# A change to a kernel

A Trainium2 kernel in raw Bass. Each change is traced through the code before it is run; then its result is given, and at the end why.

## The inputs

From the reference program:

~~~python
kernel_name = 'mk_xattn_seq_d1_seqx_r2_71ac46'
~~~

The reference program's inputs, by name, type and shape:

~~~text
x: float32 [16, 1024, 512]
ctx_1024: float32 [16, 64, 512]
mask_BxSxS2_ik1: int32 [16, 1024, 64]
L0_xattn_Wq: float32 [512, 1024]
L0_xattn_bq: float32 [1024]
L0_xattn_Wk: float32 [512, 1024]
L0_xattn_bk: float32 [1024]
L0_xattn_Wv: float32 [512, 1024]
L0_xattn_bv: float32 [1024]
L0_xattn_Wo: float32 [1024, 512]
L0_xattn_bo: float32 [512]
L0_xattn_gamma: float32 [512]
L0_xattn_beta: float32 [512]
~~~

## The kernel

This version passes the check below. Parts that the changes do not touch are left out, as marked.

~~~python
from contextlib import ExitStack
import concourse.bass as bass
from concourse import mybir
F32 = mybir.dt.float32
F16 = mybir.dt.float16
BF16 = mybir.dt.bfloat16
I32 = mybir.dt.int32
ALU = mybir.AluOpType
ACT = mybir.ActivationFunctionType
AX = mybir.AxisListType
P = 128
B, T, D = 16, 1024, 512
H, DK, NK = 16, 64, 64
HD = H * DK
HK = H * NK
DC = D // P
NP = HD // P
HALF = NK // 2
GB = 2
NG = B // GB
TT = 512
UB = T // TT
UNITS = GB * UB
NU = B * UB
TB = TT // P
KC = GB * NK
GT = NP * DC // 2
UT = NP * GB
QU = 4
FT = GT + UT
SBANKS, GBANKS, OBANKS, RBANKS = 2, 4, 3, 4
EARLY = NP // 2
W_SCALE, CTX_SCALE, X_SCALE = 64.0, 4.0, 4.0
K_SCALE, G_SCALE = 8.0, 16.0
V_SCALE, U_SCALE, P_SCALE = 32.0, 64.0, 1024.0
MASKED = -1.0e30
TINY, LN_EPS = 1e-15, 1e-5
COPIES = 3
WARM_FIRST = 10
WARM = 9
def build(nc, xT, x, ctxT, maskT, wk, wqT, wv, wo, bk, bq, bv, bo, gamma, beta,
          sel_sum_d, sel_bc_d, part_d, eye_d, out):
    scores_d = nc.dram_tensor("scores", (NU - UB, P, NP * TT), F32, kind="Internal").ap()
    u_d = nc.dram_tensor("u_halves", (B, P, NP * 2 * D), F16, kind="Internal").ap()
    with ExitStack() as ctx:
        def sb(name, shape, dt=F32, scope=ctx):
            return scope.enter_context(nc.sbuf_tensor(name, shape, dt))
# ... lines 48 to 54 left out
        ps_both = ctx.enter_context(nc.psum_tensor("ps_both", [P, 512], F32))
# ... lines 56 to 61 left out
def sum_weights(pe, bank, sel_sum, weights, i):
    for q in range(4):
        th, p = q // 2, 4 * (q % 2) + i
        mm = pe.matmul(bank[32 * q:32 * q + 32, 0:TT // 2], sel_sum[:, i // 2, :],
                       weights[:, p, th * TT // 2:(th + 1) * TT // 2],
                       start=(i == 0), stop=(i == 3), skip_group_check=True)
    return mm
def sum_added(pe, bank, sel_sum, added, i):
    for q in range(4):
        th, f = q // 2, 2 * (q % 2) + i
        mm = pe.matmul(bank[32 * q:32 * q + 32, 0:TT // 2], sel_sum[:, i, :],
                       added[:, f, th * TT // 2:(th + 1) * TT // 2],
                       start=(i == 0), stop=(i == 1), skip_group_check=True)
    return mm
def split_product(pe, out, lhs, rhs, first, last):
    (lhs_hi, lhs_lo), (rhs_hi, rhs_lo) = lhs, rhs
    pe.matmul(out, lhs_hi, rhs_hi, start=first, stop=False)
    pe.matmul(out, lhs_hi, rhs_lo, start=False, stop=False)
    return pe.matmul(out, lhs_lo, rhs_hi, start=False, stop=last)
def add_product(pe, out, lhs, rhs):
    (lhs_hi, lhs_lo), (rhs_hi, rhs_lo) = lhs, rhs
    pe.matmul(out, lhs_hi, rhs_hi, start=False, stop=False, skip_group_check=True)
    pe.matmul(out, lhs_hi, rhs_lo, start=False, stop=False, skip_group_check=True)
    return pe.matmul(out, lhs_lo, rhs_hi, start=False, stop=False, skip_group_check=True)
def project_heads(pe, banks, w_hi, w_lo, ctx_hi, ctx_lo, ready, pairs=range(NP)):
    for p in pairs:
        o = banks[p // 4][:, (p % 4) * KC:(p % 4 + 1) * KC]
        cols = slice(p * P, (p + 1) * P)
        for c in range(DC):
            mm = split_product(pe, o, (w_hi[:, c, cols], w_lo[:, c, cols]),
                               (ctx_hi[:, c, :], ctx_lo[:, c, :]), c == 0, c == DC - 1)
        if p % 4 == 3:
            mm.then_inc(ready, 1)
def rows_of(h):
    return slice(h * DK, (h + 1) * DK)
def rows_of_values(p, h):
    return rows_of(1 - h if p >= NP // 2 else h)
def four(p):
    return p // 2, 2 * (p % 2)
def keys_of(h):
    return slice(h * HALF, (h + 1) * HALF)
def fold_head_outputs(pe, banks, v, w, tiles):
    (v_hi, v_lo), (w_hi, w_lo) = v, w
    for two in (0, 2):
        for k, (values, weights) in enumerate(((v_hi, w_hi), (v_hi, w_lo), (v_lo, w_hi))):
            for bank, (p, b) in zip(banks[two:two + 2], tiles[two:two + 2]):
                for h in range(2):
                    rows = rows_of_values(p, h)
                    mm = pe.matmul(bank[rows_of(h), :], values[rows, p, b * NK:(b + 1) * NK], weights[rows, p, :],
                                   start=(k == 0), stop=(k == 2), skip_group_check=True)
    return mm
def scores_phase(nc, xT, ctxT, maskT, wk, wqT, wv, wo, bk, bq, bv, sel_bc_d, scores_d, u_d,
                 s32, sel_bc, score_max, least, key_max, early_max, neg_early, constants, minus_ones,
                 sel_sum, ps_both):
    with ExitStack() as ctx:
        def sb(name, shape, dt=F32):
            return ctx.enter_context(nc.sbuf_tensor(name, shape, dt))
        def sem(name):
            return ctx.enter_context(nc.semaphore(name))
        def bank(name):
            return ctx.enter_context(nc.psum_tensor(name, [P, 512], F32))
# ... lines 123 to 164 left out
        def column(i):
            return (0, 2, 1, 3)[i - 12] if i >= 12 else i % 4
        def chunk(i):
            return weights[i // 4][column(i)]
        def weight_parts(i):
            c, w32_i = column(i), staging(i)
            if i < 4:
                cols = slice(2 * c * P, 2 * (c + 1) * P)
                return wk_hi[:, :, cols], wk_lo[:, :, cols], w32_i.rearrange("r (c n) -> r c n", c=DC)
            if i // 4 == 2:
                return wv_hi[:, c, :], wv_lo[:, c, :], w32_i
            hi, lo = (wq_hi, wq_lo) if i < 8 else (wo_hi, wo_lo)
            return (*(w[:, 2 * c:2 * c + 2, :].rearrange("r p d -> r (p d)") for w in (hi, lo)), w32_i)
        def staging(i):
            if i < 8:
                return s32[:, i // 4, 2 * (i % 4):2 * (i % 4) + 2, :].rearrange("r p t -> r (p t)")
            return w32[:, i % 2, :]
        def w_loaded(i):
            return (w_in[i], 16) if i < 8 else (staged_in[i % 2], 16 * ((i - 8) // 2 + 1))
# ... lines 184 to 186 left out
        def quads(u, first):
            return (quad_behind_first if first else quad_behind)[u]
        def late_folds(first):
            return {1: (2, 3), 2: (4, 5), 4: (6, 7)} if first else {1: (4, 5), 3: (6, 7)}
        early_folds = {3: (0, 1), 5: (2, 3)}
        FIRST_EARLY = 2
        def u_tile(g, q, j):
            return g * FT + GT + QU * q + j, QU * q + j
        def of_folded(g, p, h):
            f, h4 = four(p)[0], four(p)[1] + h
            return g[:, f, :, :, :, keys_of(h4)].rearrange("r c b a k -> r (c b a) k")
        def by_key_halves(f):
            return f[:, :].rearrange("r (m k) -> r m k", k=HALF)
        def u_half(q, j, half):
            return u_out[:, q % 2, j // 2, j % 2, half, :]
# ... lines 202 to 204 left out
            def load_weight(i):
                if i >= 10:
                    sp.wait_ge(w_lo_done, i - 1)
                sp.dma_start(staging(i), chunk(i)).then_inc(w_loaded(i)[0], 16)
            def load_sel():
                sp.wait_ge(w_lo_done, 16)
                sp.dma_start(w32[:, 0, :], sel_bc_d).then_inc(w_loaded(16)[0], 16)
            def load_ctx(g):
                sp.dma_start(ctx32[:, :, :], ctxT[:, :, bass.ds(g * KC, KC)].rearrange("c p k -> p c k"))\
                  .then_inc(ctx_in, 16)
            def load_x(n, b, u):
                sp.wait_ge(x_lo_done, n + 1)
                sp.dma_start(x32[:, u % 2, :, :],
                             xT[bass.ds(b, 1), :, :, (u % 2) * TT:(u % 2 + 1) * TT]
                             .rearrange("a c p t -> p (a c) t")).then_inc(x_in[u % 2], 16)
            def load_mask(n, b, u):
                t0 = (u % UB) * TT
                sp.wait_ge(mask_ready, n + 1)
                for h in range(4):
                    sp.dma_start(mask32[keys_of(h), :, :],
                                 maskT[bass.ds(b, 1), :, t0:t0 + TT].rearrange("a (s k) t -> (a k) s t", s=2))\
                      .then_inc(mask_in, 16)
            def store_scores(n, u):
                sp.wait_ge(s_masked, (n + 2) * NP)
                sp.dma_start(scores_d[bass.ds(n, 1), :, :].rearrange("a p n -> p (a n)"),
                             s32[:, u % 2, :, :].rearrange("r p t -> r (p t)")).then_inc(s_stored[u % 2], 16)
            def store_u(g, q):
                for b in range(GB):
                    sp.wait_ge(f_lo_done, g * FT + GT + QU * q + 2 * (b + 1) + GBANKS)
                    for h in range(2):
                        for half in range(2):
                            f, h4 = four(q)[0], four(q)[1] + h
                            rows = slice(h * NK + half * HALF, h * NK + (half + 1) * HALF)
                            to = u_d[bass.ds(g * GB + b, 1), keys_of(h4), :]\
                                .rearrange("a r (i t n) -> (a r) i t n", i=2, t=NP // 2)[:, :, 2 * f + half, :]
                            sp.dma_start(to, u_out[rows, q % 2, b, :, :, :].rearrange("r p k d -> r p (k d)"))\
                              .then_inc(u_stored[q % 2], 16)
# ... lines 242 to 293 left out
            def project_keys(g):
                pe.wait_ge(ctx_lo_done, g + 1)
                pe.wait_ge(kv32_done, 2 * g * NP)
                project_heads(pe, ps_k, wk_hi, wk_lo, ctx_hi, ctx_lo, kv_summed)
            def keep_up(bank):
                for _ in range(WARM_FIRST):
                    pe.matmul(bank[:, :], ctx_hi[:, 0, :], ctx_hi[:, :, :].rearrange("r c k -> r (c k)"), start=True, stop=True)
# ... lines 301 to 313 left out
            def project_values(g, first):
                pe.wait_ge(c_ready, 2 * g + 1)
                if first:
                    pe.wait_ge(w_lo_done, 12)
                project_heads(pe, ps_k, wv_hi, wv_lo, ctx_hi, ctx_lo, kv_summed)
            def bias(g):
                for p in range(NP):
                    for k, half in enumerate((kv_hi, kv_lo)):
                        for h in range(2):
                            mm = pe.matmul(ps_k[h][:, 2 * p:2 * p + 2], half[rows_of(h), p, :], bq2[rows_of(h), p, :],
                                           start=(k == 0), stop=(k == 1), skip_group_check=True)
                mm.then_inc(c_summed, 1)
# ... lines 326 to 340 left out
            def before_quad(g, q, first):
                if q == 0:
                    pe.wait_ge(kv_hi_done, 2 * g + 2)
                    pe.wait_ge(kv_lo_done, 2 * g + 2)
                if first:
                    pe.wait_ge(w_lo_done, 14 if q < 2 else 16)
                pe.wait_ge(f_lo_done, u_tile(g, q, 0)[0] + QU)
            def fold_o(g, q):
                _, f = u_tile(g, q, 0)
                fold_head_outputs(pe, [ps_f[(f + j) % GBANKS] for j in range(QU)], (kv_hi, kv_lo), (wo_hi, wo_lo),
                                  [(q + j % 2 * (NP // 2), j // 2) for j in range(QU)]).then_inc(f_summed, QU)
# ... lines 352 to 377 left out
            def group(g, first, last):
                for u in range(UNITS):
                    scores(g, u, first, last)
                    if u == 0 and not first:
                        project_values(g, first)
                    if u == 2 and not last:
                        project_keys(g + 1)
# ... lines 385 to 404 left out
        def _(act):
            act.sem_inc(s_out, SBANKS)
            def split_weight(i):
                act.wait_ge(*w_loaded(i))
                hi, _, w = weight_parts(i)
                act.activation(hi, w, ACT.Copy, scale=W_SCALE).then_inc(w_hi_done, 1)
            def split_ctx(g):
                act.wait_ge(ctx_in, 16 * (g + 1))
                if not (isinstance(g, int) and g == 0):
                    act.wait_ge(kv_summed, 4 * g)
                act.activation(ctx_hi[:, :, :], ctx32[:, :, :], ACT.Copy, scale=CTX_SCALE).then_inc(ctx_hi_done, 1)
            def round_x(g, u):
                act.wait_ge(x_in[u % 2], g * (8 * UNITS) + 16 * (u // 2 + 1))
                act.wait_ge(s_summed, (g * UNITS + u + 1) * NP)
                act.activation(x_hi[:, u % 2, :, :], x32[:, u % 2, :, :], ACT.Copy, scale=X_SCALE)\
                   .then_inc(x_hi_done, 1)
            def kv_out(i, half):
                if not (isinstance(i, int) and i == 0):
                    act.wait_ge(kv_lo_done, i)
                for p in range(NP):
                    if p % 4 == 0:
                        act.wait_ge(kv_summed, 2 * i + p // 4 + 1)
                    act.activation(kv32[:, p, :], ps_k[p // 4][:, (p % 4) * KC:(p % 4 + 1) * KC], ACT.Identity,
                                   bias=bkv[:, half, p:p + 1], scale=1 / (W_SCALE * CTX_SCALE)).then_inc(kv32_done, 1)
            def first_keys_out(i):
                act.wait_ge(first_summed, i + 1)
                for j in range(2):
                    p = 2 * i + j
                    act.activation(kv32[:, p, :], ps_k[i % 2][:, j * KC:(j + 1) * KC], ACT.Identity,
                                   bias=bkv[:, 0, p:p + 1], scale=1 / (W_SCALE * CTX_SCALE)).then_inc(kv32_done, 1)
            def round_kv(i, scale):
                act.wait_ge(kv32_done, NP * (i + 1))
                act.activation(kv_hi[:, :, :], kv32[:, :, :], ACT.Copy, scale=scale).then_inc(kv_hi_done, 1)
            def round_g(g, p):
                if p == 0 and not (isinstance(g, int) and g == 0):
                    act.wait_ge(s_summed, (g * UNITS + 1) * NP + EARLY)
                for h in range(2):
                    i = 2 * p + h
                    act.wait_ge(f_summed, g * FT + i + 1)
                    act.activation(of_folded(g_hi, p, h), by_key_halves(ps_f[i % GBANKS]),
                                   ACT.Copy, scale=G_SCALE / (W_SCALE * K_SCALE)).then_inc(f_hi_done, 1)
            def round_u(g, q, first):
                if not (first and q < 2):
                    act.wait_ge(u_stored[q % 2], 4 * 32 * (2 * g + q // 2))
                for j in range(QU):
                    i, f = u_tile(g, q, j)
                    act.wait_ge(f_summed, i + 1)
                    act.activation(u_half(q, j, 0), ps_f[f % GBANKS][:, :], ACT.Copy,
                                   scale=U_SCALE / (W_SCALE * V_SCALE)).then_inc(f_hi_done, 1)
            def copy_sel():
                act.wait_ge(*w_loaded(16))
                act.activation(sel_bc[:, :, :, :].rearrange("r f t k -> r (f t k)"), w32[:, 0, :], ACT.Copy)
            def scores_out(g, u, first, last):
                n = g * UNITS + u
                def values_out():
                    act.wait_ge(f_summed, g * FT + GT)
                    act.wait_ge(c_summed, g + 1)
                    kv_out(2 * g + 1, 1)
# ... lines 463 to 470 left out
                for p in range(NP):
# ... lines 472 to 475 left out
                    act.activation(s32[:, u % 2, p, :], ps_s[p % SBANKS][:, :], ACT.Identity, bias=c_bias[:, p, u // UB:u // UB + 1],
                                   scale=1 / (G_SCALE * X_SCALE)).then_inc(s_out, 1)
                    if first and u == 1 and p == 2:
                        values_out()
# ... lines 480 to 498 left out
            def early_exps(i):
                if i == 0:
                    act.wait_ge(early_done, 1)
                    act.wait_ge(s_masked, NU * NP)
                e = s32[:, 0, :, :].rearrange("r (a b) t -> r a b t", a=2)[:, :, i:i + 1, :]
                act.activation(e, e, ACT.Exp, bias=neg_early[:, 0:1]).then_inc(early_taken, 1)
            def group(g, first, last):
                for u in range(UNITS):
                    scores_out(g, u, first, last)
            split_ctx(0)
            act.wait_ge(small_in, 48)
            act.activation(bq2[:, :, 0], bq32[:, :], ACT.Copy, scale=W_SCALE).then_inc(bq_done, 1)
            for i in range(3):
                split_weight(i)
# ... lines 513 to 530 left out
        def _(dve):
# ... lines 532 to 540 left out
            def split_weight(i):
                dve.wait_ge(w_hi_done, i + 1)
                hi, lo, w = weight_parts(i)
                dve.scalar_tensor_tensor(lo, w, W_SCALE, hi, ALU.mult, ALU.subtract).then_inc(w_lo_done, 1)
            def split_ctx(g):
                dve.wait_ge(ctx_hi_done, g + 1)
                dve.scalar_tensor_tensor(ctx_lo[:, :, :], ctx32[:, :, :], CTX_SCALE, ctx_hi[:, :, :],
                                         ALU.mult, ALU.subtract).then_inc(ctx_lo_done, 1)
            def split_x(g, u):
                dve.wait_ge(x_hi_done, g * UNITS + u + 1)
                dve.scalar_tensor_tensor(x_lo[:, u % 2, :, :], x32[:, u % 2, :, :], X_SCALE, x_hi[:, u % 2, :, :],
                                         ALU.mult, ALU.subtract).then_inc(x_lo_done, 1)
            def split_kv(i, scale):
                dve.wait_ge(kv_hi_done, i + 1)
                dve.scalar_tensor_tensor(kv_lo[:, :, :], kv32[:, :, :], scale, kv_hi[:, :, :],
                                         ALU.mult, ALU.subtract).then_inc(kv_lo_done, 1)
            def split_g(g, p):
                for h in range(2):
                    i = 2 * p + h
                    dve.wait_ge(f_hi_done, g * FT + i + 1)
                    dve.scalar_tensor_tensor(of_folded(g_lo, p, h), by_key_halves(ps_f[i % GBANKS]),
                                             G_SCALE / (W_SCALE * K_SCALE), of_folded(g_hi, p, h),
                                             ALU.mult, ALU.subtract).then_inc(f_lo_done, 1)
            def split_u(g, q):
                for j in range(QU):
                    i, f = u_tile(g, q, j)
                    dve.wait_ge(f_hi_done, i + 1)
                    dve.scalar_tensor_tensor(u_half(q, j, 1), ps_f[f % GBANKS][:, :], U_SCALE / (W_SCALE * V_SCALE),
                                             u_half(q, j, 0), ALU.mult, ALU.subtract).then_inc(f_lo_done, 1)
            def bias(g):
                dve.wait_ge(c_summed, g + 1)
# ... lines 572 to 575 left out
                for h in range(2):
                    parts = ps_k[h][:, 0:2 * NP].rearrange("r (p k) -> r p k", k=2)
                    dve.wait_ge(c_parts_done, 2 * g + h + 1)
                    dve.scalar_tensor_tensor(c_sum[:, h, :], parts[:, :, 1], 1 / (W_SCALE * K_SCALE), c_parts[:, h, :],
                                             ALU.mult, ALU.add).then_inc(c_added, 1)
                dve.wait_ge(c_added, 2 * g + 2)
                bias_of(0)
            def bias_of(b):
                for h4 in range(4):
                    for half in range(2):
                        rows = slice(b * NK + half * HALF, b * NK + (half + 1) * HALF)
                        of_keys = dve.tensor_scalar(c_bias[keys_of(h4), half::2, b], c_sum[rows, h4 % 2, h4 // 2::2],
                                                    1.0, None, ALU.mult)
                of_keys.then_inc(c_ready, 1)
            def mask(g, u):
                n = g * UNITS + u
                dve.wait_ge(mask_in, 64 * (n + 1))
                of_both = mask_add[:, u % 2, :, :].rearrange("r a t -> r (a t)")
                dve.tensor_scalar(of_both, mask32[:, :, :].rearrange("r a t -> r (a t)"), -MASKED, MASKED,
                                  ALU.mult, ALU.add).then_inc(mask_ready, 1)
                dve.wait_ge(mask_ready, n + 2)
                dve.tensor_reduce(mask_min[:, :], of_both, axis=AX.X, op=ALU.min).then_inc(least_steps, 1)
                dve.wait_ge(least_steps, 2 * n + 2)
                dve.tensor_tensor(least[:, :], least[:, :], mask_min[:, :], ALU.min).then_inc(least_steps, 1)
            def raise_max(k, p):
                dve.wait_ge(s_masked, k + NP)
                dve.wait_ge(max_steps, k + 2)
                dve.tensor_tensor(score_max[:, :], score_max[:, :], tile_max[:, (p + 1) % 2:(p + 1) % 2 + 1],
                                  ALU.max).then_inc(max_steps, 1)
            def take_early_max(k):
                dve.wait_ge(least_steps, 2 * NU + 1)
                dve.tensor_scalar(key_max[:, :], least[:, :], -1.0, MASKED, ALU.mult, ALU.add).then_inc(key_max_done, 1)
                dve.wait_ge(key_max_done, 1)
                dve.wait_ge(max_steps, k + 3)
                dve.tensor_tensor(early_max[:, :], score_max[:, :], key_max[:, :], ALU.max).then_inc(early_local, 1)
            def mask_scores(g, u, first, last):
                n = g * UNITS + u
                for p in range(NP):
# ... lines 614 to 627 left out
                    if last and u == UNITS - 1 and p == 2:
                        dve.wait_ge(early_global, 1)
                        dve.tensor_scalar(neg_early[:, :], key_max[:, :], -1.0, None, ALU.mult).then_inc(early_done, 1)
                    dve.tensor_tensor_reduce(s32[:, u % 2, p, :], s32[:, u % 2, p, :], mask_add[:, u % 2, p % 2, :],
                                             1.0, MASKED, ALU.add, ALU.max, tile_max[:, p % 2:p % 2 + 1])\
# ... lines 633 to 652 left out
            def group(g, first, last):
                dve.wait_ge(s_out, g * UNITS * NP + SBANKS)
                bias_of(1)
                for u in range(UNITS):
                    mask_scores(g, u, first, last)
            split_ctx(0)
            dve.wait_ge(bq_done, 1)
            dve.scalar_tensor_tensor(bq2[:, :, 1], bq32[:, :], W_SCALE, bq2[:, :, 0],
                                     ALU.mult, ALU.subtract).then_inc(bq_done, 1)
            for i in range(5):
                split_weight(i)
# ... lines 664 to 673 left out
            raise_max(NU * NP, NP)
            dve.wait_ge(max_steps, NU * NP + 3)
            dve.tensor_tensor(score_max[:, :], score_max[:, :], early_max[:, :], ALU.max).then_inc(all_seen, 1)
        @block.gpsimd
        def _(pool):
            pool.wait_ge(early_local, 1)
            pool.partition_all_reduce(key_max[:, :], early_max[:, :], P, bass.bass_isa.ReduceOp.max)\
                .then_inc(early_global, 1)
def output_phase(nc, x, scores_d, u_d, bo, gamma, beta, out,
                 s32, sel_sum, sel_bc, part, eye, minus_ones, score_max, neg_max, neg_early,
                 ps_sum):
    HT = TT // 2
    with ExitStack() as ctx:
        def sb(name, shape, dt=F32):
            return ctx.enter_context(nc.sbuf_tensor(name, shape, dt))
        def sem(name):
            return ctx.enter_context(nc.semaphore(name))
        def bank(name):
            return ctx.enter_context(nc.psum_tensor(name, [P, 512], F32))
        u2 = sb("u2", [P, 2, NP, 2, D], F16)
        p_hi, p_lo = sb("p_hi", [P, 2, NP, TT], F16), sb("p_lo", [P, 2, NP, TT], F16)
        y32 = sb("y32", [P, UNITS, TB, D])
        gamma_b, beta_b, bo_b = sb("gamma_b", [P, D]), sb("beta_b", [P, D]), sb("bo_b", [P, D])
        max_one = sb("max_one", [1, 1])
        rise, tiny_first = sb("rise", [P, 1]), sb("tiny_first", [P, 1])
        den = sb("den", [P, HT])
        r_hi, r_mid, r_all = sb("r_hi", [P, HT], BF16), sb("r_mid", [P, HT], BF16), sb("r_all", [P, 2, HT], BF16)
        s_more = sb("s_more", [P, 2, NP, TT])
        e_both = sb("e_both", [P, 2, NP // 2, TT])
        stats, mean_var = sb("stats", [P, TB, 6]), sb("mean_var", [P, TB, 2])
        var_eps, rstd, shift = sb("var_eps", [P, TB]), sb("rstd", [P, TB]), sb("shift", [P, TB])
        minus_half, ln_eps = sb("minus_half", [P, 1]), sb("ln_eps", [P, 1])
        less_mean, minus_one = sb("less_mean", [P, TB]), sb("minus_one", [P, 1])
        r32, rest = ps_sum[:, HT:2 * HT], ps_sum[:, 0:HT]
        ps_bc = [bank(f"ps_bc{i}") for i in range(RBANKS)]
        ps_o = [bank(f"ps_o{i}") for i in range(OBANKS)]
        bo_in, affine_in, consts_done = sem("bo_in"), sem("affine_in"), sem("consts_done")
        max_turned, max_found, max_spread, max_done = (sem(n) for n in (
            "max_turned", "max_found", "max_spread", "max_done"))
        rise_done, tiny_done = sem("rise_done"), sem("tiny_done")
        s_in = [sem(f"s_in{i}") for i in range(UNITS)]
        u_in = [sem(f"u_in{i}") for i in range(2)]
        x_in = [sem(f"xres_in{i}") for i in range(UNITS)]
        exp_done, e_added, e_summed = sem("exp_done"), sem("e_added"), sem("e_summed")
        den_done, r_done, r_hi_done = sem("den_done"), sem("r_done"), sem("r_hi_done")
        rest_done, r_mid_done, r_all_done = sem("rest_done"), sem("r_mid_done"), sem("r_all_done")
        r_spread, p_scaled = sem("r_spread"), sem("p_scaled")
        p_hi_done, p_lo_done = sem("p_hi_done"), sem("p_lo_done")
        o_written = sem("o_written")
        o_summed, y_added, mean_done = sem("o_summed"), sem("y_added"), sem("mean_done")
        eps_added, rstd_done, shift_done = sem("eps_added"), sem("rstd_done"), sem("shift_done")
        normed, scaled, shifted, bo_filled = sem("normed"), sem("scaled"), sem("shifted"), sem("bo_filled")
        last_centered, last_shifted = sem("last_centered"), sem("last_shifted")
        y_stored = [sem(f"y_stored{i}") for i in range(UNITS)]
        order = (0, 1, 4, 5, 2, 3, 6, 7)
        def by_tokens(n):
            return isinstance(n, int) and n < 2
        def pieces(n, half):
            if by_tokens(n):
                return [(j, 2 * j, half) for j in (0, 2, 1, 3)]
            return [(j, 4 * (j % 2) + 2 * half, j // 2) for j in range(RBANKS)]
        def piece(n, i):
            return pieces(n, i // RBANKS)[i % RBANKS]
        def of_pairs(a, first, th):
            return a[:, first:first + 2, th * HT:(th + 1) * HT]
        def of_bank(j):
            return ps_bc[j][:, :].rearrange("r (a t) -> r a t", a=2)
        def of_both_tiles(j):
            return ps_bc[j][:, HT:2 * HT].rearrange("r (a t) -> r a t", a=1).to_broadcast([P, 2, HT])
        def o_bank(first, u, t):
            k = u * TB + t
            return ps_o[1 if k == 0 and not first else (k - 1) % OBANKS]
        def o_since(first, u, t):
            return OBANKS if first else {0: 2, 1: 4, 2: 2, 3: 4}.get(u * TB + t, OBANKS)
        def products(first, u):
            if first and u == 0:
                return [(t, p) for p in order for t in range(2)] + [(t, p) for t in range(2, TB) for p in order]
            return [(t, p) for t in range(TB) for p in order]
        OWN_AT = 6
        def spread_at(first, u):
            return ((18, 28), (10, 20), (5, 17))[u] if first and u < 3 else (2, 15)
        def sums_at(first, u):
            return (21, 20, 17)[u] if first and u < 3 else 15
        def scores_of(u):
            return (s32 if u % UNITS < 2 else s_more)[:, u % 2, :, :]
        def tokens(a, b, u):
            t0 = (u % UB) * TT
            return a[bass.ds(b, 1), t0:t0 + TT, :].rearrange("a (n p) d -> p (a n) d", p=P)
        block = ctx.enter_context(nc.Block())
        @block.sync
        def _(sp):
            def load_scores(n, u):
                if not isinstance(n, int) or n >= UNITS:
                    sp.wait_ge(p_scaled, (n - UNITS + 1) * NP)
                sp.dma_start(scores_of(u).rearrange("r p t -> r (p t)"),
                             scores_d[bass.ds(n - UB, 1), :, :].rearrange("a p n -> p (a n)"))\
                  .then_inc(s_in[u % UNITS], 16)
            def load_x(g, u):
                s = u % UNITS
                sp.wait_ge(y_stored[s], 16 * g + 16 * (u // UNITS) + 16)
                sp.dma_start(y32[:, s, :, :], tokens(x, g * GB + u // UB, u)).then_inc(x_in[s], 16)
            def load_u(half, place):
                sp.dma_start(u2[:, half, :, :, :].rearrange("r p k d -> r (p k d)"),
                             u_d[bass.ds(place, 1), :, :].rearrange("a p n -> p (a n)")).then_inc(u_in[half], 16)
            def store_y(g, u):
                sp.wait_ge(shifted, (g * UNITS + u + 1) * TB)
                sp.dma_start(tokens(out, g * GB + u // UB, u % UNITS), y32[:, u % UNITS, :, :])\
                  .then_inc(y_stored[u % UNITS], 16)
            for i in range(UNITS):
                sp.sem_inc(y_stored[i], 16)
            def load_row(to, of):
                return sp.dma_start(to[:, :], of.rearrange("(a d) -> a d", a=1).to_broadcast([P, D]))
            load_row(bo_b, bo).then_inc(bo_in, 16)
            load_u(0, B - 1)
            load_scores(2, 2)
            for to, of in ((gamma_b, gamma), (beta_b, beta)):
                load_row(to, of).then_inc(affine_in, 16)
            load_x(0, 0)
            load_scores(3, 3)
            load_x(0, 1)
            def group(g, first, last):
                for u in range(UNITS):
                    if not last:
                        load_scores((g + 1) * UNITS + u, u)
                    if not (last and u >= UNITS - 2):
                        load_x(g, u + 2)
                    if u % UB == 0 and not (last and u == UB):
                        if not (first and u == 0):
                            sp.wait_ge(o_summed, (g * UNITS + u) * TB + 2 * TB)
                        load_u(1 - u // UB, g * GB + u // UB)
                    if not (first and u == 0):
                        store_y(g, u - 1)
# ... lines 806 to 813 left out
            for i in range(UNITS - 1):
                sp.wait_ge(y_stored[i], 16 + 16 * NG)
            sp.wait_ge(y_stored[UNITS - 1], 16 + 16 * (NG - 1 + TB))
        @block.tensor
        def _(pe):
            pe.sem_inc(o_summed, 2 * TB)
            pe.sem_inc(e_summed, 1)
            def sums(n, u):
# ... lines 822 to 828 left out
                else:
                    for i in range(2):
                        pe.wait_ge(e_added, 4 * n + 2 * i - 10)
                        mm = sum_added(pe, ps_sum, sel_sum, e_both[:, u % 2, :, :], i)
                mm.then_inc(e_summed, 1)
            def spread(n, s, half):
                if half == 0:
                    pe.wait_ge(r_all_done, n + 1)
                pe.wait_ge(p_lo_done, n * NP + half * RBANKS + RBANKS)
                of = pieces(n, half)
                for side_by_side in ((of[0:2], of[2:4]) if by_tokens(n) else (of,)):
                    for j, tile, th in side_by_side:
                        rows = slice(32 * (2 * th + tile // 4), 32 * (2 * th + tile // 4) + 32)
                        mm = pe.matmul(ps_bc[j][:, HT:2 * HT], sel_bc[rows, tile // 2, th, :], r_all[rows, s, :],
                                       start=True, stop=True, skip_group_check=True)
                    mm.then_inc(r_spread, len(side_by_side))
            def unit(g, u, first, last):
                n, s, b = g * UNITS + u, u % 2, u // UB
                more, more2 = not (last and u == UNITS - 1), not (last and u >= UNITS - 2)
                if u % UB == 0:
                    pe.wait_ge(u_in[b], 16 * g + 16)
                for k, (t, p) in enumerate(products(first, u)):
                    if p == 0:
                        pe.wait_ge(bo_filled, n * TB + t + 1)
                    if first and u == 0 and k == OWN_AT:
                        spread(0, 0, 1)
                    if more and k in spread_at(first, u):
                        spread(n + 1, 1 - s, spread_at(first, u).index(k))
                    if more2 and k == sums_at(first, u):
                        sums(n + 2, u + 2)
                    if by_tokens(n):
                        if t % 2 == 0 and p % 2 == 0:
                            pe.wait_ge(p_lo_done, n * NP + RBANKS + 2 * t + order.index(p) // 2 + 1)
                    elif t == 0 and p == 0:
                        pe.wait_ge(p_lo_done, n * NP + RBANKS + NP)
                    cols = slice(t * P, (t + 1) * P)
                    mm = add_product(pe, o_bank(first, u, t)[:, :], (p_hi[:, s, p, cols], p_lo[:, s, p, cols]),
                                     (u2[:, b, p, 0, :], u2[:, b, p, 1, :]))
                    if p == NP - 1:
                        mm.then_inc(o_summed, 1)
            def group(g, first, last):
                for u in range(UNITS):
                    unit(g, u, first, last)
            def write_once(o):
                pe.matmul(o[:, :], sel_bc[:, 0, 0, :], sel_bc[:, 0:2, :, :].rearrange("r p t k -> r (p t k)"),
                          start=True, stop=True).then_inc(o_written, 1)
            pe.matmul(ps_bc[0][0:1, 0:P], score_max[:, 0:1], eye[:, :], start=True, stop=True).then_inc(max_turned, 1)
            for t in range(2):
                write_once(o_bank(True, 0, t))
# ... lines 878 to 889 left out
        def _(act):
            def exps(n, u, half):
                if not isinstance(n, int) or n >= UB:
                    act.wait_ge(s_in[u % UNITS], 4 * n - 4 * (u % UNITS) + (16 if u % UNITS >= UB else 0))
                e = scores_of(u).rearrange("r (a b) t -> r a b t", a=2)[:, :, 2 * half:2 * half + 2, :]
                act.activation(e, e, ACT.Exp, bias=neg_max[:, 0:1]).then_inc(exp_done, 1)
            def r_first(n):
                act.wait_ge(r_done, n + 1)
                act.activation(r_hi[:, :], r32, ACT.Copy).then_inc(r_hi_done, 1)
            def r_second(n):
                act.wait_ge(rest_done, n + 1)
                act.activation(r_mid[:, :], rest, ACT.Copy).then_inc(r_mid_done, 1)
            def round_p(n, s, *which):
                for i in which:
                    j, first_pair, th = piece(n, i)
                    if i == 0:
                        act.wait_ge(o_summed, TB * n + TB)
                    act.wait_ge(p_scaled, n * NP + i + 1)
                    act.activation(of_pairs(p_hi[:, s, :, :], first_pair, th), of_bank(j), ACT.Copy).then_inc(p_hi_done, 1)
            def fill(n, first, u, t):
                u = u % UNITS
                act.wait_ge(y_added, n * TB + t + 1 + TB - o_since(first, u, t))
                act.activation(o_bank(first, u, t)[:, :], bo_b[:, :], ACT.Copy, scale=P_SCALE * U_SCALE).then_inc(bo_filled, 1)
            def norm(g, u, t):
                if isinstance(g, int) and g == NG - 1 and u == UNITS - 1:
                    return
                act.wait_ge(shift_done, (g * UNITS + u) * TB + t + 1 + TB)
                y = y32[:, u, t, :]
                act.activation(y, y, ACT.Identity, bias=shift[:, t:t + 1], scale=rstd[:, t:t + 1]).then_inc(normed, 1)
            def fill_next(g, first, u, t):
                fill(g * UNITS + u + 1, first and u < UNITS - 1, u + 1, t)
            def group(g, first, last):
                for u in range(UNITS):
                    if first and u == 0:
                        first_unit()
                        continue
# ... lines 926 to 929 left out
                    if not turns:
                        fill(n, first, u, 2)
                    if more:
                        round_p(n + 1, s, 0, 1, 2, 3)
                    former = (g if u else g - 1, (u - 1) % UNITS)
                    norm(*former, 2)
                    if more3:
                        exps(n + 3, u + 3, 0)
                    if turns:
                        fill(n, first, u, 2)
                    if more:
                        round_p(n + 1, s, 4)
                    fill(n, first, u, 3)
                    if more:
                        round_p(n + 1, s, 5)
                    norm(*former, 3)
                    if more:
                        round_p(n + 1, s, 6, 7)
                        if u < UNITS - 1:
                            fill_next(g, first, u, 0)
                    if more3:
                        exps(n + 3, u + 3, 1)
                    if more2:
                        r_first(n + 2)
                    norm(g, u, 0)
# ... lines 955 to 961 left out
            def first_fill(t):
                act.wait_ge(o_written, t + 1 if t < 2 else 2 + 2 * WARM + 2)
                fill(0, True, 0, t)
            def first_unit():
# ... lines 966 to 984 left out
            def quarter_exps(i):
                e = s32[:, 1, :, :].rearrange("r (a b) t -> r a b t", a=2)[:, :, i:i + 1, :]
                done = act.activation(e, e, ACT.Exp, bias=neg_max[:, 0:1])
                if i % 2 == 1:
                    done.then_inc(exp_done, 1)
            act.sem_inc(exp_done, 2)
            act.wait_ge(max_done, 1)
            act.activation(rise[:, :], neg_max[:, :], ACT.Exp, bias=neg_early[:, 0:1], scale=-1.0).then_inc(rise_done, 1)
            quarter_exps(0)
            quarter_exps(1)
# ... lines 995 to 1009 left out
        def _(dve):
# ... lines 1011 to 1013 left out
            def invert(n, tiny=TINY):
                dve.wait_ge(e_summed, n + 1)
                dve.tensor_scalar(den[:, :], ps_sum[:, 0:HT], tiny, None, ALU.add).then_inc(den_done, 1)
                dve.wait_ge(den_done, n + 1)
                dve.reciprocal(r32, den[:, :]).then_inc(r_done, 1)
            def second_part(n):
                dve.wait_ge(r_hi_done, n + 1)
                dve.scalar_tensor_tensor(rest, r_hi[:, :], part[:, 0:1], r32, ALU.mult, ALU.add)\
                   .then_inc(rest_done, 1)
            def third_part(n, s=None):
                s = n % 2 if s is None else s
                dve.wait_ge(r_mid_done, n + 1)
                if not (isinstance(n, int) and n < 2):
                    dve.wait_ge(r_spread, (n - 1) * NP)
                dve.scalar_tensor_tensor(r_all[:, s, :], r_mid[:, :], part[:, 1:2], rest, ALU.mult, ALU.add)\
                   .then_inc(r_all_done, 1)
            def scale_p(n, u, i):
                j, first_pair, th = piece(n, i)
                dve.wait_ge(r_spread, n * NP + i + 1)
                dve.tensor_tensor(of_bank(j), of_pairs(scores_of(u), first_pair, th), of_both_tiles(j), ALU.mult).then_inc(p_scaled, 1)
            def split_p(n, s, i):
                j, first_pair, th = piece(n, i)
                dve.wait_ge(p_hi_done, n * NP + i + 1)
                at = lambda a: of_pairs(a[:, s, :, :], first_pair, th)
                dve.tensor_tensor(at(p_lo), of_bank(j), at(p_hi), ALU.subtract).then_inc(p_lo_done, 1)
            def residual(g, u, t, first):
                n = g * UNITS + u
                k = n * TB + t
                if t == 0:
                    dve.wait_ge(x_in[u], 16 * g + 16)
                dve.wait_ge(o_summed, k + 1 + 2 * TB)
                dve.wait_ge(shift_done, k + 1)
                y = y32[:, u, t, :]
                dve.scalar_tensor_tensor(y, o_bank(first, u, t)[:, :], 1 / (P_SCALE * U_SCALE), y, ALU.mult, ALU.add)\
                   .then_inc(y_added, 1)
                dve.wait_ge(y_added, k + 1 + TB)
                dve.bn_stats(stats[:, t, :], y)
                dve.drain()
                dve.bn_aggr(mean_var[:, t, :], stats[:, t, :]).then_inc(mean_done, 1)
                if isinstance(g, int) and g == NG - 1 and u == UNITS - 1:
                    finish(u, t)
            def finish(u, t):
                k = (NU - UNITS + u) * TB + t + 1
                y = y32[:, u, t, :]
                if t == 0:
                    dve.wait_ge(affine_in, 32)
                dve.wait_ge(mean_done, k)
                dve.scalar_tensor_tensor(y, y, mean_var[:, t, 0:1], gamma_b[:, :], ALU.subtract, ALU.mult)\
                   .then_inc(last_centered, 1)
                dve.wait_ge(rstd_done, k)
                dve.wait_ge(last_centered, t + 1)
                dve.scalar_tensor_tensor(y, y, rstd[:, t:t + 1], beta_b[:, :], ALU.mult, ALU.add)\
                   .then_inc(last_shifted, 1)
            def half(n, u, h, behind_first=None, behind_third=None):
# ... lines 1068 to 1080 left out
            def first_unit():
                half(0, 0, 1, second_part, third_part)
                residual(0, 0, 0, True)
                half(1, 1, 0)
                residual(0, 0, 1, True)
                invert(2)
                residual(0, 0, 2, True)
                half(1, 1, 1, second_part, third_part)
                residual(0, 0, 3, True)
# ... lines 1090 to 1109 left out
            dve.wait_ge(max_turned, 1)
            dve.tensor_reduce(max_one[0:1, 0:1], ps_bc[0][0:1, 0:P], axis=AX.X, op=ALU.max).then_inc(max_found, 1)
            dve.wait_ge(max_spread, 1)
            dve.tensor_scalar(neg_max[:, :], ps_bc[0][:, P:P + 1], 1.0, None, ALU.mult).then_inc(max_done, 1)
            dve.wait_ge(rise_done, 1)
            dve.tensor_scalar(tiny_first[:, :], rise[:, :], TINY, None, ALU.mult).then_inc(tiny_done, 1)
            dve.wait_ge(tiny_done, 1)
            invert(0, tiny_first[:, 0:1])
# ... lines 1118 to 1125 left out
        @block.gpsimd
        def _(pool):
            pool.memset(minus_half[:, :], -0.5).then_inc(consts_done, 1)
            pool.memset(minus_one[:, :], -1.0).then_inc(consts_done, 1)
            pool.memset(ln_eps[:, :], LN_EPS).then_inc(consts_done, 1)
            pool.wait_ge(consts_done, 3)
            pool.wait_ge(affine_in, 32)
            def inv_std(g, u, t):
                k = (g * UNITS + u) * TB + t + 1
                pool.wait_ge(mean_done, k)
                pool.tensor_tensor(var_eps[:, t:t + 1], mean_var[:, t, 1:2], ln_eps[:, :], ALU.add)\
                    .then_inc(eps_added, 1)
                pool.tensor_tensor(less_mean[:, t:t + 1], mean_var[:, t, 0:1], minus_one[:, :], ALU.mult)
                pool.wait_ge(eps_added, k)
                pool.tensor_tensor(rstd[:, t:t + 1], var_eps[:, t:t + 1], minus_half[:, :], ALU.pow)\
                    .then_inc(rstd_done, 1)
                pool.wait_ge(rstd_done, k)
                pool.tensor_tensor(shift[:, t:t + 1], less_mean[:, t:t + 1], rstd[:, t:t + 1], ALU.mult)\
                    .then_inc(shift_done, 1)
            def affine(g, u, t):
                k = (g * UNITS + u) * TB + t + 1
                y = y32[:, u, t, :]
                pool.wait_ge(normed, k)
                pool.tensor_tensor(y, y, gamma_b[:, :], ALU.mult).then_inc(scaled, 1)
                pool.wait_ge(scaled, k)
                pool.tensor_tensor(y, y, beta_b[:, :], ALU.add).then_inc(shifted, 1)
            def add_keys(n, u, i):
                f = (0, 2, 1, 3)[i]
                pool.wait_ge(exp_done, 2 * n + i // 2 + 1)
                e = scores_of(u)
                pool.tensor_tensor(e_both[:, u % 2, f, :], e[:, 2 * f, :], e[:, 2 * f + 1, :], ALU.add).then_inc(e_added, 1)
            def group(g, first, last):
                for u in range(UNITS):
# ... lines 1159 to 1177 left out
def kernel(**inputs):
# ... lines 1179 to 1182 left out
    def columns(v):
        return v.reshape(-1, P).T
# ... lines 1185 to 1217 left out
    for name, v in arrays.items():
        arrays[name] = v = np.ascontiguousarray(v)
        aps[name] = nc.dram_tensor(name + "_in", v.shape, mybir.dt.from_np(v.dtype), kind="ExternalInput").ap()
    out = nc.dram_tensor("out", (B, T, D), F32, kind="ExternalOutput").ap()
# ... lines 1222 to 1226 left out
~~~

## The check

Each version is built for the chip and then run in the instruction-level simulator with its race detector on. The run must end, and the outputs must be finite and agree with the reference within bounds. A version can fail by a data race, a semaphore race, a deadlock, NaN or inf, wrong values, a read of memory that it has not written, or a refusal by the build. The simulator fills memory that was never written with NaN and refuses most reads of bytes that still belong to an earlier tile.

## Change 1, to the kernel above

~~~diff
--- before.py
+++ after.py
@@ -700,7 +700,7 @@
         r_hi, r_mid, r_all = sb("r_hi", [P, HT], BF16), sb("r_mid", [P, HT], BF16), sb("r_all", [P, 2, HT], BF16)
         s_more = sb("s_more", [P, 2, NP, TT])
         e_both = sb("e_both", [P, 2, NP // 2, TT])
-        stats, mean_var = sb("stats", [P, TB, 6]), sb("mean_var", [P, TB, 2])
+        stats, mean_var = sb("stats", [P, TB + 1, 6]), sb("mean_var", [P, TB, 2])
         var_eps, rstd, shift = sb("var_eps", [P, TB]), sb("rstd", [P, TB]), sb("shift", [P, TB])
         minus_half, ln_eps = sb("minus_half", [P, 1]), sb("ln_eps", [P, 1])
         less_mean, minus_one = sb("less_mean", [P, TB]), sb("minus_one", [P, 1])
@@ -724,6 +724,7 @@
         eps_added, rstd_done, shift_done = sem("eps_added"), sem("rstd_done"), sem("shift_done")
         normed, scaled, shifted, bo_filled = sem("normed"), sem("scaled"), sem("shifted"), sem("bo_filled")
         last_centered, last_shifted = sem("last_centered"), sem("last_shifted")
+        half_summed, half_added = sem("half_summed"), sem("half_added")
         y_stored = [sem(f"y_stored{i}") for i in range(UNITS)]
         order = (0, 1, 4, 5, 2, 3, 6, 7)
         def by_tokens(n):
@@ -745,6 +746,8 @@
             return ps_o[1 if k == 0 and not first else (k - 1) % OBANKS]
         def o_since(first, u, t):
             return OBANKS if first else {0: 2, 1: 4, 2: 2, 3: 4}.get(u * TB + t, OBANKS)
+        def half_bank(t, half):
+            return ps_bc[0][:, HT:2 * HT] if half else o_bank(False, UNITS - 1, t)[:, 0:D // 2]
         def products(first, u):
             if first and u == 0:
                 return [(t, p) for p in order for t in range(2)] + [(t, p) for t in range(2, TB) for p in order]
@@ -842,6 +845,14 @@
                         mm = pe.matmul(ps_bc[j][:, HT:2 * HT], sel_bc[rows, tile // 2, th, :], r_all[rows, s, :],
                                        start=True, stop=True, skip_group_check=True)
                     mm.then_inc(r_spread, len(side_by_side))
+            def last_tile(t, s, b):
+                for half in range(2):
+                    of = slice(half * D // 2, (half + 1) * D // 2)
+                    for p in order:
+                        mm = add_product(pe, half_bank(t, half),
+                                         (p_hi[:, s, p, t * P:(t + 1) * P], p_lo[:, s, p, t * P:(t + 1) * P]),
+                                         (u2[:, b, p, 0, of], u2[:, b, p, 1, of]))
+                    mm.then_inc(o_summed if half else half_summed, 1)
             def unit(g, u, first, last):
                 n, s, b = g * UNITS + u, u % 2, u // UB
                 more, more2 = not (last and u == UNITS - 1), not (last and u >= UNITS - 2)
@@ -850,6 +861,10 @@
                 for k, (t, p) in enumerate(products(first, u)):
                     if p == 0:
                         pe.wait_ge(bo_filled, n * TB + t + 1)
+                    if last and u == UNITS - 1 and t == TB - 1:
+                        if p == 0:
+                            last_tile(t, s, b)
+                        continue
                     if first and u == 0 and k == OWN_AT:
                         spread(0, 0, 1)
                     if more and k in spread_at(first, u):
@@ -910,6 +925,13 @@
                 u = u % UNITS
                 act.wait_ge(y_added, n * TB + t + 1 + TB - o_since(first, u, t))
                 act.activation(o_bank(first, u, t)[:, :], bo_b[:, :], ACT.Copy, scale=P_SCALE * U_SCALE).then_inc(bo_filled, 1)
+            def fill_halves(n, t):
+                act.wait_ge(y_added, n * TB + t + 1 + TB - OBANKS)
+                act.wait_ge(p_lo_done, (n + 1) * NP + RBANKS)
+                for half in range(2):
+                    done = act.activation(half_bank(t, half), bo_b[:, half * D // 2:(half + 1) * D // 2], ACT.Copy,
+                                          scale=P_SCALE * U_SCALE)
+                done.then_inc(bo_filled, 1)
             def norm(g, u, t):
                 if isinstance(g, int) and g == NG - 1 and u == UNITS - 1:
                     return
@@ -939,7 +961,10 @@
                         fill(n, first, u, 2)
                     if more:
                         round_p(n + 1, s, 4)
-                    fill(n, first, u, 3)
+                    if last and u == UNITS - 1:
+                        fill_halves(n, 3)
+                    else:
+                        fill(n, first, u, 3)
                     if more:
                         round_p(n + 1, s, 5)
                     norm(*former, 3)
@@ -1041,17 +1066,34 @@
                 k = n * TB + t
                 if t == 0:
                     dve.wait_ge(x_in[u], 16 * g + 16)
-                dve.wait_ge(o_summed, k + 1 + 2 * TB)
+                if not (isinstance(g, int) and g == NG - 1 and u == UNITS - 1 and t == TB - 1):
+                    dve.wait_ge(o_summed, k + 1 + 2 * TB)
                 dve.wait_ge(shift_done, k + 1)
                 y = y32[:, u, t, :]
-                dve.scalar_tensor_tensor(y, o_bank(first, u, t)[:, :], 1 / (P_SCALE * U_SCALE), y, ALU.mult, ALU.add)\
-                   .then_inc(y_added, 1)
-                dve.wait_ge(y_added, k + 1 + TB)
-                dve.bn_stats(stats[:, t, :], y)
-                dve.drain()
-                dve.bn_aggr(mean_var[:, t, :], stats[:, t, :]).then_inc(mean_done, 1)
+                if isinstance(g, int) and g == NG - 1 and u == UNITS - 1 and t == TB - 1:
+                    by_halves(first, u, t)
+                else:
+                    dve.scalar_tensor_tensor(y, o_bank(first, u, t)[:, :], 1 / (P_SCALE * U_SCALE), y, ALU.mult, ALU.add)\
+                       .then_inc(y_added, 1)
+                    dve.wait_ge(y_added, k + 1 + TB)
+                    dve.bn_stats(stats[:, t, :], y)
+                    dve.drain()
+                    dve.bn_aggr(mean_var[:, t, :], stats[:, t, :]).then_inc(mean_done, 1)
                 if isinstance(g, int) and g == NG - 1 and u == UNITS - 1:
                     finish(u, t)
+            def by_halves(first, u, t):
+                for half in range(2):
+                    of = slice(half * D // 2, (half + 1) * D // 2)
+                    if half:
+                        dve.wait_ge(o_summed, NU * TB + 2 * TB)
+                    else:
+                        dve.wait_ge(half_summed, 1)
+                    dve.scalar_tensor_tensor(y32[:, u, t, of], half_bank(t, half), 1 / (P_SCALE * U_SCALE),
+                                             y32[:, u, t, of], ALU.mult, ALU.add).then_inc(half_added, 1)
+                    dve.wait_ge(half_added, half + 1)
+                    dve.bn_stats(stats[:, t + half, :], y32[:, u, t, of])
+                dve.drain()
+                dve.bn_aggr(mean_var[:, t, :], stats[:, t:t + 2, :].rearrange("r a s -> r (a s)")).then_inc(mean_done, 1)
             def finish(u, t):
                 k = (NU - UNITS + u) * TB + t + 1
                 y = y32[:, u, t, :]
@@ -1135,10 +1177,14 @@
                 pool.wait_ge(mean_done, k)
                 pool.tensor_tensor(var_eps[:, t:t + 1], mean_var[:, t, 1:2], ln_eps[:, :], ALU.add)\
                     .then_inc(eps_added, 1)
-                pool.tensor_tensor(less_mean[:, t:t + 1], mean_var[:, t, 0:1], minus_one[:, :], ALU.mult)
+                is_last = isinstance(g, int) and g == NG - 1 and u == UNITS - 1
+                if not is_last:
+                    pool.tensor_tensor(less_mean[:, t:t + 1], mean_var[:, t, 0:1], minus_one[:, :], ALU.mult)
                 pool.wait_ge(eps_added, k)
                 pool.tensor_tensor(rstd[:, t:t + 1], var_eps[:, t:t + 1], minus_half[:, :], ALU.pow)\
                     .then_inc(rstd_done, 1)
+                if is_last:
+                    return
                 pool.wait_ge(rstd_done, k)
                 pool.tensor_tensor(shift[:, t:t + 1], less_mean[:, t:t + 1], rstd[:, t:t + 1], ALU.mult)\
                     .then_inc(shift_done, 1)
~~~

### Trace

**1. The hunks in order.**
- `stats` grows from `TB` to `TB + 1` = 5 slots of 6 floats, which is 24 bytes per partition.
- Semaphores `half_summed` and `half_added` are new.
- `half_bank(t, half)` gives columns 0:256 of an output bank, or columns 256:512 of `ps_bc[0]`.
- PE gains `last_tile`. `unit` calls it for t = 3 of the last unit and skips the ordinary products there.
- ACT gains `fill_halves(n, 3)`, which replaces `fill(n, first, u, 3)` in the last unit.
- DVE `residual` sends that tile to `by_halves`. Its full-width add, its `y_added` increment and its single `bn_stats` go.
- Pool `inv_std` in the last unit drops `less_mean`, the `rstd_done` wait and `shift`/`shift_done`.

**2. Shapes and constants.** UNITS = 4, TB = 4, NU = 32, NG = 8, HT = 256, D = 512. The last unit is n = 31 and its last tile is k = 127. `slice(half * D // 2, (half + 1) * D // 2)` gives 0:256 and 256:512. `o_bank(False, 3, 3)` has its local k = 15, so it is `ps_o[14 % 3]` = `ps_o[2]`. Both halves are [128, 256] fp32, and each stays inside one 2 KiB bank. The operands `u2[:, b, p, 0, of]` are 256 wide and match.

**3. PE loop.** For the last unit, `products` yields t = 0..3 with `order` starting at p = 0. At (3, 0), `pe.wait_ge(bo_filled, n * TB + t + 1)` waits for 128, then `last_tile` runs 8 pairs twice. At (3, 1) and later, `continue` skips. Does the skip lose a spread, a sum or a wait? `more` and `more2` are both False here, and the `p_lo_done` wait belongs to t == 0, which still runs. Nothing is lost. `o_summed` still rises by one for the tile, through the half 1 branch.

**4. Do the matmuls accumulate on the fill?** `add_product` uses `start=False`, and ACT's writes do not set written bits. The Trainium skill's PSUM page says such a matmul adds where the bit is set and overwrites where it is clear. For half 1, the last PE write to `ps_bc[0]` before this is the spread for n = 31, half 1: `pe.matmul(ps_bc[j][:, HT:2 * HT], ..., start=True`. Its stationary operand is 128 columns wide, so all four quadrants have the bits of columns 256:512 set. Its `start` also clears columns 0:256, but the new half does not use them. `scale_p` then writes the bank from DVE, which leaves the bits alone. The bias is therefore added to. For half 0, `ps_o[2]` was accumulated into at tile 124 with `start=False`, which leaves its bits set, and no later start touches it. Both halves hold.

**5. May ACT overwrite `ps_o[2]`?** Its previous tile has local k = 12, which is tile 124 globally. `fill_halves` waits for `y_added` at 124 + 3 + 1 + 4 - 3 = 129. `residual` waits for `k + 1 + TB` after its own add, so tile 124 brings the count to 129. The old fill had the same number, because `o_since(False, 3, 3)` falls to OBANKS = 3. Closed.

**6. May ACT overwrite `ps_bc[0]`?** Its readers are `round_p(31, ...)` on ACT and `split_p(31, ...)` on DVE, and `scale_p` writes it. The new wait is `p_lo_done >= (n + 1) * NP + RBANKS` = 260. PE's own wait for all eight pieces is `n * NP + RBANKS + NP` = 248 + 4 + 8 = 260, so the offset of 4 agrees. At 260 every split of unit 31 is complete, and each split follows its round, scale and spread through `p_hi_done`, `p_scaled` and `r_spread`. No spread for n = 32 exists. There is neither a race nor a bank collision.

**7. Can that wait hang?** The increments to 260 need `round_p(31, ...)`, which ACT issues inside unit 30, ahead of `fill_halves`. They also need DVE work on unit 31's pieces. DVE's exact order in `group` is left out, but PE already needed 260 before t = 0 of unit 31, and none of that chain waits on tile 127. The ACT instruction that follows, `norm(*former, 3)`, feeds affine and store work for unit 30, not those splits. No cycle appears.

**8. One increment for two fills.** Only the second activation carries `bo_filled`. Is the first complete by then? The TensorE page calls ACT strict FIFO, and both are activations on one datapath. The second has no dependence on the first's output, and its completion follows it in order. PE therefore begins half 0 after both fills.

**9. Bank overlap between PE and DVE.** `half_summed` rides the last matmul of half 0, and matmuls complete in program order by the TensorE page. DVE then reads `ps_o[2]` while PE writes `ps_bc[0]`, a different bank. DVE reads `ps_bc[0]` only after `o_summed` reaches 128 + 8 = 136. The initial 8 plus 128 tiles makes exactly 136.

**10. DVE statistics.** `half_added` is waited at 1 and then 2 before each `bn_stats` reads its half, so same-engine read-after-write is covered. The second add writes columns 256:512, disjoint from the first `bn_stats` input. The stats slots are 3 and 4 of 5. `dve.drain()` stands before `bn_aggr`, which reads a contiguous [P, 12], meaning two 6-float records over 256 elements each. Is a 12-wide input legal? The Trainium skill does not say. The aggregation takes records of fixed size and both counts are equal, so the mean and variance should match the full row. This is the least documented point. Each add has one PSUM and one SBUF tensor input, which is legal.

**11. Missing `y_added` for tile 127.** The largest printed wait outside `residual`'s own is 129, in step 5. With the final increment gone the count ends at 131. `finish` reads `y` after `half_added` 2 and `mean_done` 128, and `bn_aggr` still increments `mean_done`. No printed wait needs 132.

**12. Pool removal.** `shift_done` carries an offset of TB, seen in `norm`'s wait, so it now ends at 4 + 124 = 128. `residual` waits at most for `k + 1` = 128, and that wait was kept. `norm` returns for the last unit, so nobody reads the last unit's `shift`. `less_mean` was only an input to `shift`. `finish` takes `mean_var` and `rstd`, and `rstd_done` is still incremented to 128. The `eps_added` wait before `pow` stays. The removed `rstd_done` wait only guarded the removed multiply.

**13. `rstd` slot reuse.** ACT's `norm(*former, 3)` reads `rstd[:, 3]` of unit 30 before Pool writes it again. What orders these is Pool's place for `affine` in `group`, which is left out. The edit adds no earlier write: `pow` still waits for `mean_done`, and `by_halves` signals that only after both halves are summed.

**14. Agreement on which tile is split.** PE and ACT use `last and u == UNITS - 1`, while DVE and Pool use `isinstance(g, int) and g == NG - 1`. The calls are left out. `finish` was already chosen by the latter test, and the printed names point to the same group.

**15. Weighing.** No fault was found. The riskiest new access is the accumulation in `ps_bc[0][:, HT:2 * HT]`. Its bits are set by the spread with `start=True`, and its reuse is ordered by `act.wait_ge(p_lo_done, (n + 1) * NP + RBANKS)`. What remains open is the 12-wide `bn_aggr` input and the unseen group bodies. The forecast is a pass.

Verdict before the run: it passes the check (chance of passing: 88 in 100).

### Result

The version passed the check. It also gave the right result on a Trainium2 chip.

## Why change 1 passed

A near version failed with a data race:

~~~text
PsumBankConflict: PSUM bank conflict (core 0): DVE READ(ps_o2) and the earlier PE WRITE(ps_o2) both use PSUM bank 7, partitions 0-31, and nothing orders them: the earlier instruction is PE instruction #10844 and engine DVE is only synchronized with PE instructions through #10822.
Prior Instruction I-7496 :  PE Matmult out=[dt.float32@ps_o2_set+256:[[512, 128], [1, 256]]] in=[dt.float16@u2_set+15616:[[16384, 128], [1, 256]], dt.float16@p_hi_set+8064:[[8192, 128], [1, 128]]] start_tensor_calc=False stop_tensor_calc=False tile_size=(128, 128) tile_position=(0, 0) 
[cut]
~~~

From that version to this one:

~~~diff
--- before.py
+++ after.py
@@ -747,4 +747,6 @@
         def o_since(first, u, t):
             return OBANKS if first else {0: 2, 1: 4, 2: 2, 3: 4}.get(u * TB + t, OBANKS)
+        def half_bank(t, half):
+            return ps_bc[0][:, HT:2 * HT] if half else o_bank(False, UNITS - 1, t)[:, 0:D // 2]
         def products(first, u):
             if first and u == 0:
@@ -848,5 +850,5 @@
                     of = slice(half * D // 2, (half + 1) * D // 2)
                     for p in order:
-                        mm = add_product(pe, o_bank(False, UNITS - 1, t)[:, of],
+                        mm = add_product(pe, half_bank(t, half),
                                          (p_hi[:, s, p, t * P:(t + 1) * P], p_lo[:, s, p, t * P:(t + 1) * P]),
                                          (u2[:, b, p, 0, of], u2[:, b, p, 1, of]))
@@ -924,4 +926,11 @@
                 act.wait_ge(y_added, n * TB + t + 1 + TB - o_since(first, u, t))
                 act.activation(o_bank(first, u, t)[:, :], bo_b[:, :], ACT.Copy, scale=P_SCALE * U_SCALE).then_inc(bo_filled, 1)
+            def fill_halves(n, t):
+                act.wait_ge(y_added, n * TB + t + 1 + TB - OBANKS)
+                act.wait_ge(p_lo_done, (n + 1) * NP + RBANKS)
+                for half in range(2):
+                    done = act.activation(half_bank(t, half), bo_b[:, half * D // 2:(half + 1) * D // 2], ACT.Copy,
+                                          scale=P_SCALE * U_SCALE)
+                done.then_inc(bo_filled, 1)
             def norm(g, u, t):
                 if isinstance(g, int) and g == NG - 1 and u == UNITS - 1:
@@ -953,5 +962,8 @@
                     if more:
                         round_p(n + 1, s, 4)
-                    fill(n, first, u, 3)
+                    if last and u == UNITS - 1:
+                        fill_halves(n, 3)
+                    else:
+                        fill(n, first, u, 3)
                     if more:
                         round_p(n + 1, s, 5)
@@ -1077,5 +1089,5 @@
                     else:
                         dve.wait_ge(half_summed, 1)
-                    dve.scalar_tensor_tensor(y32[:, u, t, of], o_bank(first, u, t)[:, of], 1 / (P_SCALE * U_SCALE),
+                    dve.scalar_tensor_tensor(y32[:, u, t, of], half_bank(t, half), 1 / (P_SCALE * U_SCALE),
                                              y32[:, u, t, of], ALU.mult, ALU.add).then_inc(half_added, 1)
                     dve.wait_ge(half_added, half + 1)
~~~

The weak point is the overlap made by summing the last tile in halves. DVE reads half 0 as soon as `half_summed` reaches 1, while PE is still issuing half 1. `half_bank` keeps this legal: half 0 is in `ps_o[2]` columns 0:256, half 1 in `ps_bc[0][:, HT:2 * HT]`, a different PSUM bank.

The near version used `o_bank(False, UNITS - 1, t)[:, of]` for both halves. Its message shows this: PE writes 256 columns at `ps_o2_set+256`, DVE reads `ps_o2`, both in bank 7, and DVE is synchronized only through PE #10822 against #10844. A half is 8 × 3 = 24 matmuls, so the write is likely the 22nd of half 1. The columns are disjoint, but the PSUM page guards by bank × quadrant, not address, and the message applies the same rule.

The borrowed bank is free because of `act.wait_ge(p_lo_done, (n + 1) * NP + RBANKS)`, which is 260: the last split of unit 31. It adds correctly because the last spread's `start=True` matmul left the written bits of columns 256:512 set, so the seed from `fill_halves` is added to. No run shown lacks that wait or those bits: not run.

The trace in hindsight. The forecast was right. Step 9 decided it: DVE reads `ps_o[2]` while PE writes `ps_bc[0]`, a different bank. Steps 4 to 6 close the reuse: 129 for `y_added`, 260 for `p_lo_done`, and the bits.

Step 1 is false where it says "5 slots of 6 floats, which is 24 bytes per partition": five slots are 120 bytes; 24 is the growth. Nothing rested on it.

The pass settles the 12-wide `bn_aggr` input of step 10, on the chip too. Steps 7, 13 and 14 rested partly on the left-out `group` bodies, and the starting offsets used in steps 6 and 12 are not printed. Step 8 inferred the first fill's completion from FIFO order; the race detector accepted it.

To carry over. When a PSUM tile is split so that one engine reads the first part while PE still accumulates the second, check that the parts lie in different banks (or quadrants), since disjoint columns do not help. For a borrowed bank, check that its last readers are waited for and that its written bits suit the seed.
